# A change to a kernel

A Trainium2 kernel in raw Bass. Each change is traced through the code before it is run; then its result is given, and at the end why.

## The inputs

From the reference program:

~~~python
kernel_name = 'mk_adaln_attn_ffn_d1_seqx_r8_7fe160'
~~~

The reference program's inputs, by name, type and shape:

~~~text
x: float32 [128, 32, 512]
itok_B_0_15: int32 [128]
itok_B_8_3872: int32 [128]
L0_cond_weights: float32 [16, 32, 32]
L0_attn_Wq_c: float32 [192, 512]
L0_attn_bq_c: float32 [192]
L0_attn_Wq_up: float32 [6144, 192]
L0_attn_bq_up: float32 [6144]
L0_attn_Wkv_c: float32 [128, 512]
L0_attn_bkv_c: float32 [128]
L0_attn_Wkv_up: float32 [8192, 64]
L0_attn_bkv_up: float32 [8192]
L0_attn_Wo: float32 [512, 128]
L0_attn_bo: float32 [512]
L0_cond2_log_dt: float32 [32]
L0_cond2_C: float32 [32, 64, 2]
L0_cond2_log_A_real: float32 [32, 64]
L0_cond2_A_imag: float32 [32, 64]
L0_cond2_D: float32 [32]
L0_ffn_qweight: int32 [512, 384]
L0_ffn_weight_scale: float32 [512, 1]
L0_ffn_weight_zero_point: float32 [512, 1]
L0_ffn_bias: float32 [512]
~~~

## The kernel

This version passes the check below. Parts that the changes do not touch are left out, as marked.

~~~python
from contextlib import ExitStack
import math
import concourse.bass as bass
from concourse import mybir
F32 = mybir.dt.float32
F32R = mybir.dt.float32r
I32 = mybir.dt.int32
ALU = mybir.AluOpType
ACT = mybir.ActivationFunctionType
AX = mybir.AxisListType
P = 128
B, C, T = 128, 32, 512
NH = 32
# ... lines 14 to 17 left out
TT = T // P
QUADS = NH // 4
NPAIR = NH // 2
# ... lines 21 to 23 left out
ST = SB * C
HT = ST // 2
NS = B // SB
GH = NH // 2
GP = GH // 2
# ... lines 29 to 50 left out
def f(ap):
    return ap.bitcast(F32)
def exp_begun(dve, chain, x, k, poly):
    chain(dve.tensor_scalar(x, x, -87.0, 88.3, ALU.max, ALU.min))
    chain(dve.tensor_scalar(k, x, LOG2E, MAGIC, ALU.mult, ALU.add))
    chain(dve.tensor_scalar(k, k, MAGIC, None, ALU.subtract))
# ... lines 57 to 72 left out
def reduce_angle(dve, chain, theta, k):
    chain(dve.tensor_scalar(k, theta, INV_2PI, MAGIC, ALU.mult, ALU.add))
    chain(dve.tensor_scalar(k, k, MAGIC, None, ALU.subtract))
# ... lines 76 to 78 left out
    chain(dve.tensor_scalar(k, k, MAGIC, -2 * math.pi, ALU.subtract, ALU.mult))
# ... lines 80 to 92 left out
def build(nc, d, out):
    mem = Memory(nc)
    scratch_taps = [nc.dram_tensor(f"taps_scratch{n}", (C, KROW), F32, kind="Internal").ap() for n in range(3)]
    ps = mem.ctx.enter_context(nc.psum_tensor("ps", [P, 8, 512], F32))
# ... lines 97 to 104 left out
    row_stat = t("row_stat", [P, 4, 2 * GP])
# ... lines 106 to 133 left out
    q_high, q_low = ([t(f"q_{part}{n}", [P, ST], F32R, at=(q_at + (2 * k + n) * 2 * KB if n < 2 else h_at + 2 * k * KB))
# ... lines 135 to 137 left out
    m_high = t("m_high", [P, NPAIR, 3, P], F32R, at=m_at)
    m_low = t("m_low", [P, NPAIR, 3, P], F32R, at=m_at + 24 * KB)
    wvT_high = t("wvT_high", [P, NPAIR, P], F32R, at=wvT_at)
    wvT_low = t("wvT_low", [P, NPAIR, P], F32R, at=wvT_at + 8 * KB)
# ... lines 142 to 144 left out
    z_high = t("z_high", [P, 4, GP, P], F32R, at=zh_at)
    z_low = t("z_low", [P, 4, GP, P], F32R, at=zl_at)
    pT = t("pT", [P, 4, 2, GP, C], at=zl_at + 8 * KB)
    sc = t("sc", [P, 4, 2, GP, C], at=sc_at)
    pT_low = t("pT_low", [P, 4, 2, GP, C], F32R, at=sc_at)
    pT_high = t("pT_high", [P, 4, 2, GP, C], F32R, at=ph_at)
# ... lines 151 to 153 left out
    wq_rope = t("wq_rope", [P, NPAIR, QL], at=o_at)
# ... lines 155 to 191 left out
    R, RX = 6, 10
    sc_last = t("sc_last", [P, 4, 2, 2, 4, C], at=wcT_at)
    pT_low_last = t("pT_low_last", [P, 4, 2, 2, 4, C], F32R, at=wcT_at)
    pT_last = t("pT_last", [P, 4, 2, 4, C], at=h_at + 4 * KB)
    pT_high_last = t("pT_high_last", [P, 4, 2, 2, 4, C], F32R, at=ph_at)
    qw = t("qw", [P, TT, 3 * P], I32, at=wcT_at)
    un = t("un", [P, P, 4], I32, at=wcT_at + 6 * KB)
    mask = t("mask", [P, TT, B], at=wcT_at + 8 * KB)
    len_i = t("len_i", [P, B], I32, at=wcT_at + 10 * KB)
    len_f = t("len_f", [P, B], at=wcT_at + 10 * KB + 512)
    zp = t("zp", [P, TT], at=wcT_at + 11 * KB)
    wf = [t(f"wf{n}", [P, T], at=at) for n, at in enumerate((h_at + 4 * KB, h_at + 6 * KB, x_at + 2 * KB, wcT_at))]
    wo_raw = t("wo_raw", [P, TT, VH], at=x_at)
    woT_high = t("woT_high", [VH, T], F32R, at=x_at + 2 * KB)
    zr = t("zr", [P, TT], at=wcT_at + 11 * KB + 64)
    wfT_a = t("wfT_a", [P, TT, HALF], F32R, at=m_at)
    wfT_b = t("wfT_b", [P, TT, HALF + 2], F32R, at=m_at + 4 * KB)
    s_row = t("s_row", [P, T], at=m_at + 8 * KB + 32)
    z_row = t("z_row", [P, T], at=m_at + 32 * KB)
    c_row = t("c_row", [P, T], at=m_at + 34 * KB)
    x_s = [t(f"x_s{n}", [B, T], at=(m_at + (24 + 2 * n) * KB if n < 4 else m_at + (28 + 2 * n) * KB if n < 6 else
                                    zh_at + (2 * n - 12) * KB)) for n in range(RX)]
    toep_high = [t(f"toep_high{n}", [P, T], F32R, at=m_at + (12 + 2 * n) * KB) for n in range(R)]
    toep_low = [t(f"toep_low{n}", [P, T], F32R, at=(q_at + 2 * n * KB if n < 4 else h_at + (2 * n - 8) * KB))
                for n in range(R)]
    toep_far = [t(f"toep_far{n}", [P, P], at=at) for n, at in enumerate(
        (m_at + 10 * KB + 64, m_at + 10 * KB + 576, m_at + 10 * KB + 1088, mix_at, mix_at + 512, m_at + 32 * KB))]
    bo = t("bo", [P, T], at=m_at + 40 * KB)
    fb = t("fb", [P, T], at=m_at + 42 * KB)
    woT_low = t("woT_low", [VH, T], F32R, at=m_at + 44 * KB)
    x1 = [t(f"x1_{n}", [B, T], at=qt_at + n * 2 * KB) for n in range(2)]
    o_high = [t(f"o_high{n}", [VH, 4, B], F32R, at=qt_at + (4 + 2 * n) * KB) for n in range(2)]
    o_low = [t(f"o_low{n}", [VH, 4, B], F32R, at=qt_at + (8 + 2 * n) * KB) for n in range(2)]
    x1T_high = [t(f"x1T_high{n}", [P, TT, B], F32R, at=qt_at + 12 * KB + 2560 * n) for n in range(2)]
    x1T_low = [t(f"x1T_low{n}", [P, TT, B], F32R, at=qt_at + 17 * KB + 2560 * n) for n in range(2)]
    x1T_far = [t(f"x1T_far{n}", [P, B], at=qt_at + 22 * KB + 512 * n) for n in range(2)]
    y = [t(f"y{n}", [P, TT, B], at=zl_at + 2 * n * KB) for n in range(2)]
    y_high = [t(f"y_high{n}", [P, TT, B], F32R, at=zl_at + (4 + 2 * n) * KB) for n in range(2)]
    y_low = [t(f"y_low{n}", [P, TT, B], F32R, at=qt_at + (24 + 2 * n) * KB) for n in range(2)]
    y_sum = [t(f"y_sum{n}", [B, 1], at=wcT_at + 11 * KB + 128 + 32 * n) for n in range(2)]
    res = [t(f"res{n}", [B, T], at=(qt_at + (28 + 2 * n) * KB if n < 2 else m_at + 46 * KB)) for n in range(3)]
    weight_names = ("wc_in wq_in0 wq_in1 wk_in wv_in bias_in cond_in ident_ready const_ready wcT_ready wcT_high_done "
                    "wcT_done lat_ready lat_done fold_ready fold_high fold_done wvT_ready wvT_high_done wvT_done "
                    "cond_step row_ready blocks_ready mix_ready delta_ready chosen_ready chooser_ready first_mix bq_turned bq_copied bias_ready bias_done mb_done "
                    "c_zero x1_loaded").split()
    attention_names = ("x_loaded c_loaded h_ready h_high_done h_low_done q_ready kv_ready "
                       "qca_ready q_high_done q_crossed q_done q_copied kv_done ct_ready ct_high_done ct_done t_ready qt_done s_ready s_taken "
                       "max_done sub_done exp_done sum_done inv_done norm_done turn_done ph_done pl_done z_ready "
                       "zh_done zl_done out_done o_done qt_last").split()
    taps_names = ("ssm_in step ssm_const zero_ready sin_go sin_done par_ready par_turned parT_done turn_go turn_sin "
                  "decay_go decay_done pool_step gf_ready taps_ready taps_done taps_stored").split()
    ffn_names = "ffn_in wo_in len_in one_ready row_in wf_ready wfT_ready wfT_done c_done oh_early ol_early woT_ready woT_high_done woT_done".split()
    channel_names = ("bias2_in xb_done oh_done ol_done a_ready x1_done x1b_done b_ready x1T_far_done x1T_high_done x1T_done conv_ready y_done "
                     "yh_done yl_done yl_last f_half res_half f_ready f_scaled sum_taken f_rested res_done").split()
    s = {n: mem.sem(n) for n in weight_names + attention_names + taps_names + ffn_names + channel_names}
    gather_in = [mem.sem(f"gather_in{n}") for n in range(2)]
    ring_x = [mem.sem(f"ring_x{n}") for n in range(RX)]
    ring_toep = [mem.sem(f"ring_toep{n}") for n in range(R)]
    stored = [mem.sem(f"stored{n}") for n in range(3)]
    BT, BS, BZ, BO, BX = 0, 2, 4, 6, 7
    ZBANK = ((BZ, BZ + 1), (BT, BT + 1), (BS, BS + 1), (BX, BZ))
    FOLD_BANK = (BT, BS)
    CHOSEN_BANK = (BZ + 1, BX)
    SBANK = (BT, BT + 1, BS, BS + 1)
    LAT_BANK = (BO, BX) + (BO,) * (QUADS - 2)
    TURN_BANK = (BS,) + (BZ,) * (QUADS - 1)
    MIX_BANK = (BT, BS)
    FFN_BANK = (BX, BZ, BZ + 1, BX)
    LAST_SBANK = (BS, BS + 1, BZ, BZ + 1)
# ... lines 261 to 266 stand in the diff
    pT_two = lambda m_: pT_last[:, 2 * m_:2 * m_ + 2].rearrange("p n b a c -> p n (b a c)")
    two_of = lambda tile, u, m_: tile[:, 2 * m_:2 * m_ + 2, u - LAST].rearrange("p n b a c -> p n (b a c)")
    EARLY = B - SB
    by_h = lambda n, hs: parT[:, n, hs].unsqueeze(2).unsqueeze(3).broadcast_to([P, HC, 4, LA])
    by_l = lambda tile: tile[:].rearrange("p (x c) -> p x c", x=4).unsqueeze(1).broadcast_to([P, HC, 4, LA])
    th_of = lambda hs: theta[:, hs, :].rearrange("p h (x c) -> p h x c", x=4)
    def x_arrived(i):
        return s[("x_loaded", "x1_loaded")[i % 2]], 16 * (i // 2 + 1)
    def mix_of(i):
        return mix if i % 2 == 0 else mix_first if i == 1 else mix_odd
    x_v = d["x"].rearrange("(g b) c t -> (b c) g t", b=4)
    def tiles(tile):
        return tile[:].rearrange("b (t j) -> b t j", t=TT)
    def backwards(tile):
        return tiles(tile)[:, :, ::-1]
    with nc.Block() as block:
        @block.sync
        def _(sp):
            wq_c, wkv_c = d["L0_attn_Wq_c"], d["L0_attn_Wkv_c"]
            sp.dma_start(wc_raw[:, 0, :], wq_c[0:P, :]).then_inc(s["wc_in"], 16)
            sp.dma_start(wc_raw[0:64, 1, :], wq_c[P:QL, :]).then_inc(s["wc_in"], 16)
            sp.dma_start(wc_raw[64:P, 1, :], wq_c[0:64, :]).then_inc(s["wc_in"], 16)
            sp.dma_start(wc_raw[:, 2, :], wkv_c).then_inc(s["wc_in"], 16)
            sp.dma_start(x_in[0][:], x_v[:, 0:2, :]).then_inc(s["x_loaded"], 16)
            wkv = d["L0_attn_Wkv_up"].rearrange("(h n) c -> n h c", h=NH)
            sp.dma_start(wk[:], wkv[0:NOPE]).then_inc(s["wk_in"], 16)
            sp.dma_start(x_in[1][:], x_v[:, 2:4, :]).then_inc(s["x1_loaded"], 16)
            wq = d["L0_attn_Wq_up"].rearrange("(h n) c -> n h c", h=NH)
            for n in range(2):
                hs = slice(n * NH // 2, (n + 1) * NH // 2)
                pairs = slice(n * NPAIR // 2, (n + 1) * NPAIR // 2)
                arrived = (s["wq_in0"], s["wq_in1"])[n]
                sp.dma_start(wq_nope[:, hs, 0:QL], wq[0:NOPE, hs]).then_inc(arrived, 16)
                for e in range(2):
                    sp.dma_start(wq_rope[64 * e:64 * e + 64, pairs, :],
                                 wq[NOPE:QH, n * NH // 2 + e:(n + 1) * NH // 2:2]).then_inc(arrived, 16)
            sp.dma_start(wv[:], wkv[NOPE:NOPE + VH]).then_inc(s["wv_in"], 16)
            sp.wait_ge(s["zero_ready"], 1)
            for n in range(3):
                sp.dma_start(scratch_taps[n][:, 0:KPAD], zero[:]).then_inc(s["taps_stored"], 16)
            def load_x(i):
                sp.wait_ge(s["h_ready"], 2 * i - 2)
                sp.dma_start(x_in[i % 2][:], x_v[:, 2 * i:2 * i + 2, :]).then_inc(x_arrived(i)[0], 16)
            def load_latent(k):
                sp.wait_ge(s["ct_done"], k + 1)
                if k >= 1:
                    sp.wait_ge(s["z_ready"], 8 * k)
                else:
                    sp.wait_ge(s["c_zero"], 1)
                for b in range(4):
                    for half in range(2):
                        row = 64 * (b % 2) + 32 * half
                        sp.dma_start(f(c_tok[row:row + 32, :, b // 2:8:2, 64 * half:64 * half + 64]),
                                     f(ctok[32 * b:32 * b + 32, :, :, :])).then_inc(s["c_loaded"], 16)
            load_x(2)
            load_x(3)
            load_latent(0)
            for k in range(2, NS):
                load_x(2 * k)
                load_latent(k - 1)
                if k == 5:
                    sp.wait_ge(s["taps_done"], 5)
                    for n, part in enumerate((taps_high, taps_low, taps)):
                        sp.dma_start(scratch_taps[n][:, KPAD:KPAD + T].rearrange("h (a c) -> a h c", a=LA),
                                     f(part) if n < 2 else part).then_inc(s["taps_stored"], 16)
                load_x(2 * k + 1)
            sp.wait_ge(s["kv_ready"], NS)
            sp.dma_start(qw[:], d["L0_ffn_qweight"].rearrange("(t n) k -> n t k", n=P)).then_inc(s["ffn_in"], 16)
            sp.dma_start(zp[:], d["L0_ffn_weight_zero_point"].rearrange("(t n) a -> n (t a)", n=P),
# ... lines 336 to 357 left out
            def load(c):
                sp.wait_ge(s["conv_ready"], c - R + 1)
# ... lines 360 to 385 left out
        def _(pool):
# ... lines 387 to 458 left out
            def prob_low(u, n):
                pool.wait_ge(s["ph_done"], 4 * u + n + 1)
                pool.tensor_tensor(flat(pT_low[:, n]), flat(pT[:, n]), f(flat(pT_high[:, n])), ALU.subtract).then_inc(s["pl_done"], 1)
            def prob_low_two(u, m_):
                pool.wait_ge(s["ph_done"], 4 * u + 2 * m_ + 2)
                pool.tensor_tensor(two_of(pT_low_last, u, m_), pT_two(m_), f(two_of(pT_high_last, u, m_)),
                                   ALU.subtract).then_inc(s["pl_done"], 2)
# ... lines 466 to 504 left out
            chain(pool.tensor_scalar(c_row[:], c_row[:], MAGIC, None, ALU.subtract))
            chain(pool.tensor_tensor(c_row[:], c_row[:], z_row[:], ALU.subtract))
# ... lines 507 to 511 left out
            pool.tensor_tensor(o_low[0][:, :, 0:EARLY], o_sum[:, 0:4, 0:EARLY], f(o_high[0][:, :, 0:EARLY]),
                               ALU.subtract).then_inc(s["ol_early"], 1)
# ... lines 514 to 519 left out
            for c in range(C + LAG):
# ... lines 521 to 524 left out
                if 0 <= c - 2 < C - 1:
# ... lines 526 to 529 left out
                    pool.tensor_tensor(y_low[q][:], y[q][:], f(y_high[q][:]), ALU.subtract).then_inc(s["yl_done"], 1)
# ... lines 531 to 533 left out
        def _(pe):
# ... lines 535 to 562 left out
            def project_ab(k):
                for tt in range(TT):
                    mm = three(ps[:, BX, :], wcT_high[:, tt, 0, :], wcT_low[:, tt, 0, :], h_high[:, :, tt, :],
# ... lines 566 to 619 left out
            def values_weights(n):
# ... lines 621 to 626 left out
                for p in range(4 * n, 4 * n + 4):
                    mm = pe.transpose(ps[:, BX, (p % 4) * P:(p % 4 + 1) * P],
# ... lines 629 to 637 left out
            def fold(u, j0, j1):
# ... lines 639 to 652 left out
                def by_high(j):
# ... lines 654 to 663 left out
                    for c in (0, 2, 1):
                        if c == 1 and g == 0 and j == 0:
                            pe.wait_ge(s["q_crossed"], 2 * k + 2)
                        both(j, m_high, q_high, c, start=(c == 0))
                        both(j, m_low, q_high, c)
                def by_low(j):
                    if g == 0 and j == 0:
                        pe.wait_ge(s["q_done"], 2 * k + 2)
                    both(j, m_high, q_low, 0)
                    both(j, m_high, q_low, 2)
                    if g == 0 and j == 0:
                        pe.wait_ge(s["q_copied"], 2 * k + 2)
                    both(j, m_high, q_low, 1, stop=True)
# ... lines 677 to 729 left out
            def values_last(n):
                if n == 0:
                    pe.wait_ge(s["s_taken"], 4 * NU + 4)
                if n == 3:
                    pe.wait_ge(s["zl_done"], 8 * LAST + 1)
                    pe.wait_ge(s["woT_done"], 1)
# ... lines 736 to 760 left out
            def output(u, n):
# ... lines 762 to 768 left out
                for a in (2 * n, 2 * n + 1):
                    p = GP * g + a
                    mm = three(ps[:, BO, :], wvT_high[:, p, :], wvT_low[:, p, :],
                               z_high[:, :, a, :], z_low[:, :, a, :], p == 0, p == NPAIR - 1)
                if n == 3:
                    mm.then_inc(s["out_done"], 1)
            def output_last(half):
                pe.wait_ge(s["zl_done"], 8 * LAST + 4 * half + 4)
                for a in range(GP):
                    p = GP + a
                    part = lambda tile: tile[:, 2 * half:2 * half + 2, a, :]
                    mm = three(ps[:, BO, HALF * half:HALF * half + HALF], wvT_high[:, p, :], wvT_low[:, p, :],
                               part(z_high), part(z_low), False, half == 1 and a == GP - 1)
                if half == 1:
                    mm.then_inc(s["out_done"], 1)
            def tap_products(n):
# ... lines 785 to 789 left out
                for h in range(16 * n, 16 * n + 16):
                    mm = pe.matmul(ps[0:LA, BX, (h % 16) * LC:(h % 16 + 1) * LC], g_t[:, h, :],
# ... lines 792 to 802 left out
            def turned_wo():
                pe.wait_ge(s["wo_in"], 16)
                pe.wait_ge(s["zl_done"], 8 * LAST)
                for n in range(TT):
                    mm = pe.transpose(ps[:, BX, n * P:(n + 1) * P], wo_raw[:, n, :], ident[:])
# ... lines 808 to 833 left out
            project_ab(0)
            pe.wait_ge(s["wk_in"], 16)
            products(0)
            project_kv(0)
            turned_weights(0)
            products(1)
            products(2)
            turned_weights(1)
            for g in range(4):
                fold(0, 4 * g, 4 * g + 4)
                products(g + 3)
                turned_weights(g + 2)
                values_weights(g)
            products(7)
            for n in range(4):
                scores(0, n)
            turn_latent(0)
            for u in range(1, LAST):
                for j in range(4):
                    fold(u, 4 * j, 4 * j + 4)
                    if u == 1 and j < 2:
                        turned_weights(6 + j)
                if u == 1:
                    turned_par()
                for n in range(4):
                    values(u - 1, n)
                for n in range(4):
                    scores(u, n)
                if u % 2 == 0:
                    turn_latent(u // 2)
                output(u - 1, 0)
                if u == LAST - 1:
                    turned_ffn(0)
                i = u + 1
                if u % 2 == 1 and i < 2 * NS:
                    mixed_x(i)
                    mixed_x(i + 1)
                    output(u - 1, 1)
                    output(u - 1, 2)
                    project_ca(i // 2)
                    project_ab(i // 2)
                    project_kv(i // 2)
                    output(u - 1, 3)
                else:
                    output(u - 1, 1)
                    if u == 8:
                        tap_products(0)
                    if u == LAST - 1:
                        turned_ffn(1)
                    output(u - 1, 2)
                    if u == LAST - 1:
                        turned_ffn(2)
                    output(u - 1, 3)
                    if u == LAST - 1:
                        turned_ffn(3)
                    if u == 8:
                        tap_products(1)
            for j in range(2):
                fold(LAST, 4 * j, 4 * j + 4)
            values_late(0)
            for n in range(4):
                scores_half(0, n)
            for n in range(1, 4):
                values_late(n)
            fold(LAST, 8, 12)
            turned_wo()
            fold(LAST, 12, 16)
            output(LAST - 1, 0)
            for n in range(4):
# ... lines 903 to 908 stand in the diff
                output_last(half)
            def attention_out(c):
                q, g, j = c % 2, (c // 4) % 2, c % 4
                pe.wait_ge(s["ol_done"], c // 4 + 1)
                if c < 4:
                    pe.wait_ge(s["ol_early"], 1)
                if c == 0:
                    pe.wait_ge(s["woT_done"], 1)
                    pe.wait_ge(s["zl_done"], 8 * NU)
                if c >= 2:
                    pe.wait_ge(s["x1_done"], c - 1)
                a = ps[:, q, :]
                pe.matmul(a, o_high[g][:, j, :], woT_high[:], start=True, stop=False)
                pe.matmul(a, o_high[g][:, j, :], woT_low[:], start=False, stop=False)
                pe.matmul(a, o_low[g][:, j, :], woT_high[:], start=False, stop=True).then_inc(s["a_ready"], 1)
            def turned(c):
                q = c % 2
                pe.wait_ge(s["x1_done"], c + 1)
                if c >= 2:
                    pe.wait_ge(s["x1T_done"], c - 1)
                else:
                    pe.wait_ge(s["s_taken"], 4 * NU + 4)
                for t_ in range(TT):
                    mm = pe.transpose(ps[:, 2 + q, t_ * P:(t_ + 1) * P], x1[q][:, t_ * P:(t_ + 1) * P], ident[:])
                mm.then_inc(s["b_ready"], 1)
            def convolved(c):
                q = c % 2
                pe.wait_ge(s["x1T_done"], c + 1)
                pe.wait_ge(s["x1T_far_done"], c + 1)
                pe.wait_ge(ring_toep[c % R], 48 * (c // R + 1))
                if c >= 2:
                    pe.wait_ge(s["y_done"], c - 1)
                for e in range(TT - 1):
                    rows = slice(e * P, (e + 1) * P)
                    high, low = (tile[q][:, 0:TT - e, :].rearrange("p t b -> p (t b)") for tile in (x1T_high, x1T_low))
                    three(ps[:, 4 + q, e * P:T], toep_high[c % R][:, rows], toep_low[c % R][:, rows], high, low, e == 0, False)
                mm = pe.matmul(ps[:, 4 + q, (TT - 1) * P:T], toep_far[c % R][:], x1T_far[q][:], start=False, stop=True)
                mm.then_inc(s["conv_ready"], 1)
            def projected(c):
                q, bank = c % 2, f_bank(c)
                pe.wait_ge(s["yl_done"], c + 1)
                if c == C - 2:
                    pe.wait_ge(s["x1T_done"], C)
                elif 1 <= c < C - 2:
                    pe.wait_ge(s["res_done"], c)
                else:
                    pe.wait_ge(s["o_done"], 2 * NS)
                    pe.wait_ge(s["woT_done"], 1)
                    pe.wait_ge(s["one_ready"], 1)
                for k in range(TT):
                    for part in (y_high[q], y_low[q]):
                        first, last = k == 0 and part is y_high[q], k == TT - 1 and part is y_low[q]
                        pe.matmul(ps[:, bank, 0:HALF], part[:, k, :], wfT_a[:, k, :], start=first, stop=last)
                        mm = pe.matmul(ps[:, bank + 1, 0:HALF + 2], part[:, k, :], wfT_b[:, k, :], start=first, stop=last)
                mm.then_inc(s["f_ready"], 1)
            def projected_last():
                q, bank = (C - 1) % 2, f_bank(C - 1)
                pe.wait_ge(s["yl_last"], 1)
                pe.wait_ge(s["x1_done"], C)
                for n, (weights, width) in enumerate(((wfT_b, HALF + 2), (wfT_a, HALF))):
                    for k in range(TT):
                        for part in (y_high[q], y_low[q]):
                            mm = pe.matmul(ps[:, bank + 1 - n, 0:width], part[:, k, :], weights[:, k, :],
                                           start=(k == 0 and part is y_high[q]), stop=(k == TT - 1 and part is y_low[q]))
                    mm.then_inc(s["f_half"], 1)
# ... lines 974 to 983 stand in the diff
        @block.scalar
        def _(act):
            col = lambda ap: ap.rearrange("(p a) -> p a", a=1)
            act.dma_start(cond_all[:], d["itok_B_0_15"].partition_broadcast(P)).then_inc(s["cond_in"], 16)
            act.dma_start(cond_w[:], d["L0_cond_weights"].rearrange("(k s) c e -> (s c) k e", k=4)).then_inc(s["cond_in"], 16)
            act.dma_start(bq_raw[:], d["L0_attn_bq_up"].rearrange("(h n) -> h n", h=NH)).then_inc(s["bias_in"], 16)
            act.dma_start(bkv_raw[:], d["L0_attn_bkv_up"].rearrange("(h n) -> h n", h=NH)).then_inc(s["bias_in"], 16)
            act.dma_start(bq_c[:, 0:1], col(d["L0_attn_bq_c"][0:P])).then_inc(s["bias_in"], 16)
            act.dma_start(bq_c[0:64, 1:2], col(d["L0_attn_bq_c"][P:QL])).then_inc(s["bias_in"], 16)
            act.dma_start(bq_c[64:P, 1:2], col(d["L0_attn_bq_c"][0:64])).then_inc(s["bias_in"], 16)
            act.dma_start(bkv_c[:], col(d["L0_attn_bkv_c"])).then_inc(s["bias_in"], 16)
            def mixed_high(i):
                for n in range(2):
                    act.wait_ge(s["h_ready"], 2 * i + n + 1)
                    act.copy(h_high[:, i % 2, 2 * n:2 * n + 2, :].rearrange("p a n -> p (a n)"),
                             ps[:, MIX_BANK[i % 2] + n, :]).then_inc(s["h_high_done"], 1)
            def projected_ca(k):
                if k == 0:
                    act.wait_ge(s["bias_in"], 16 * 6)
                act.wait_ge(s["qca_ready"], k + 1)
                act.activation(q_high[2][:], ps[:, BZ + 1, :], ACT.Identity,
                               bias=bq_c[:, 1:2]).then_inc(s["q_high_done"], 1)
                act.wait_ge(s["q_high_done"], 2 * k + 1)
                act.copy(q_high[1][64:P, :], f(q_high[2][0:64, :])).then_inc(s["q_crossed"], 1)
            def projected_ab(k):
                act.wait_ge(s["q_ready"], k + 1)
                act.activation(q_high[0][:], ps[:, BX, :], ACT.Identity,
                               bias=bq_c[:, 0:1]).then_inc(s["q_high_done"], 1)
                act.wait_ge(s["q_high_done"], 2 * k + 2)
                act.copy(q_high[1][0:64, :], f(q_high[0][64:P, :])).then_inc(s["q_crossed"], 1)
            def projected_kv(k):
                act.wait_ge(s["kv_ready"], k + 1)
                act.activation(kv[:], ps[:, BZ, :], ACT.Identity, bias=bkv_c[:, 0:1]).then_inc(s["kv_done"], 1)
            def latent(k):
                act.wait_ge(s["ct_ready"], k + 1)
                if k >= 1:
                    act.wait_ge(s["c_loaded"], 128 * k)
                act.copy(ctok[:, 0, :, :].rearrange("p g c -> p (g c)"), ps[:, BZ + 1, 0:4 * KVL]).then_inc(s["ct_high_done"], 1)
            def lat_taken(g):
                act.wait_ge(s["lat_ready"], g + 1)
                if g >= 2:
                    act.wait_ge(s["fold_ready"], g - 1)
                act.copy(lat[g % 2][:], ps[:, LAT_BANK[g], 0:2 * QL + 2].rearrange("p (a c) -> p a c", a=2)[:, :, 0:QL]
                         ).then_inc(s["lat_done"], 1)
            def weights_high(g):
                act.wait_ge(s["fold_ready"], g + 1)
                act.copy(m_high[:, 2 * g:2 * g + 2].rearrange("p a c n -> p a (c n)"),
                         ps[:, TURN_BANK[g]:TURN_BANK[g] + 2, 0:3 * P]).then_inc(s["fold_high"], 1)
            def angle_sin(c):
                act.wait_ge(s["turn_go"], c + 1)
                act.activation(theta[:, HC * c:HC * c + HC, :], theta[:, HC * c:HC * c + HC, :],
                               ACT.Sin).then_inc(s["turn_sin"], 1)
            def decay_exp(c):
                act.wait_ge(s["decay_go"], c + 1)
                act.activation(turns, turns, ACT.Exp).then_inc(s["decay_done"], 1)
            def fold(u, j0, j1):
                if u == 0 and j0 == 0:
                    act.wait_ge(s["wcT_ready"], 3)
                    act.wait_ge(s["taps_stored"], 48)
                    act.wait_ge(s["bias_done"], 2)
                for j in range(j0, j1):
                    h = GH * (u % 2) + j
                    if j == GH - 1 and 1 <= u < LAST:
                        continue
                    if u < 2 and j % 4 == 0:
                        act.wait_ge(s["mb_done"], 2 * (h // 4) + 2)
                    act.wait_ge(s["t_ready"], GH * u + j + 1)
                    act.activation(qt[:, j, :], ps[:, FOLD_BANK[(j // 2) % 2] + j % 2, :], ACT.Identity,
                                   bias=m_bias[:, h:h + 1]).then_inc(s["qt_done"], 1)
# ... lines 1053 to 1067 left out
            def values(u, n):
# ... lines 1069 to 1074 left out
                for e in range(2):
                    act.copy(z_high[:, n].rearrange("p a (b e c) -> p e b a c", b=2, e=2)[:, e],
                             ps[:, banks[e], :].rearrange("p (b a c) -> p b a c", b=2, a=GP)
# ... lines 1078 to 1095 left out
            def wo_high():
                act.wait_ge(s["woT_ready"], 1)
                act.copy(woT_high[:], ps[:, BX, :]).then_inc(s["woT_high_done"], 1)
# ... lines 1099 to 1114 left out
            for g in range(4):
# ... lines 1116 to 1119 left out
                act.copy(wvT_high[:, 4 * g:4 * g + 4, :].rearrange("p a n -> p (a n)"),
                         ps[:, BX, :]).then_inc(s["wvT_high_done"], 1)
# ... lines 1122 to 1247 left out
            for c in range(C + LAG):
                if c % 4 == 1 and c // 4 + 1 < C // 4:
                    split(c // 4 + 1)
                if 0 <= c - 1 < C:
                    q = (c - 1) % 2
                    act.wait_ge(s["b_ready"], c)
                    if c - 1 >= 2:
                        act.wait_ge(s["conv_ready"], c - 2)
                    act.copy(x1T_far[q][:], ps[:, 2 + q, 0:P]).then_inc(s["x1T_far_done"], 1)
                    act.copy(x1T_high[q][:].rearrange("p t b -> p (t b)"), ps[:, 2 + q, :]).then_inc(s["x1T_high_done"], 1)
# ... lines 1258 to 1264 left out
        def _(dve):
            rows = lambda n: flat(sc[:, n]).rearrange("p (r c) -> p r c", c=C)
            stat = lambda n: row_stat[:, n, :]
            wide = lambda n: stat(n).unsqueeze(2).broadcast_to([P, 2 * GP, C])
# ... lines 1269 to 1273 left out
            def mixed_low(i):
                for n in range(2):
                    dve.wait_ge(s["h_high_done"], 2 * i + n + 1)
                    dve.tensor_tensor(h_low[:, i % 2, 2 * n:2 * n + 2, :].rearrange("p a n -> p (a n)"),
                                      ps[:, MIX_BANK[i % 2] + n, :],
                                      f(h_high[:, i % 2, 2 * n:2 * n + 2, :].rearrange("p a n -> p (a n)")),
                                      ALU.subtract).then_inc(s["h_low_done"], 1)
            def projected_ca(k):
                dve.wait_ge(s["q_high_done"], 2 * k + 1)
                dve.scalar_tensor_tensor(out=q_low[2][:], in0=ps[:, BZ + 1, :], scalar=bq_c[:, 1:2], in1=f(q_high[2][:]),
                                         op0=ALU.add, op1=ALU.subtract).then_inc(s["q_done"], 1)
                dve.wait_ge(s["q_done"], 2 * k + 1)
                dve.tensor_copy(q_low[1][64:P, :], f(q_low[2][0:64, :])).then_inc(s["q_copied"], 1)
            def projected_ab(k):
                dve.wait_ge(s["q_high_done"], 2 * k + 2)
                dve.scalar_tensor_tensor(out=q_low[0][:], in0=ps[:, BX, :], scalar=bq_c[:, 0:1], in1=f(q_high[0][:]),
                                         op0=ALU.add, op1=ALU.subtract).then_inc(s["q_done"], 1)
                dve.wait_ge(s["q_done"], 2 * k + 2)
                dve.tensor_copy(q_low[1][0:64, :], f(q_low[0][64:P, :])).then_inc(s["q_copied"], 1)
            def latent(k):
                dve.wait_ge(s["ct_high_done"], k + 1)
                dve.tensor_tensor(ctok[:, 1, :, :].rearrange("p g c -> p (g c)"), ps[:, BZ + 1, 0:4 * KVL],
                                  f(ctok[:, 0, :, :]).rearrange("p g c -> p (g c)"), ALU.subtract).then_inc(s["ct_done"], 1)
            def weights_low(g):
                dve.wait_ge(s["fold_high"], g + 1)
                pair = lambda tile: tile[:, 2 * g:2 * g + 2].rearrange("p a c n -> p a (c n)")
                dve.tensor_tensor(pair(m_low), ps[:, TURN_BANK[g]:TURN_BANK[g] + 2, 0:3 * P], f(pair(m_high)),
                                  ALU.subtract).then_inc(s["fold_done"], 1)
# ... lines 1302 to 1304 left out
            def below_max(u, n):
# ... lines 1306 to 1308 left out
                dve.tensor_tensor(rows(n), rows(n), wide(n), ALU.subtract).then_inc(s["sub_done"], 1)
# ... lines 1310 to 1320 left out
            def values(u, n):
                banks = LATE_ZBANK[n] if u == LAST - 1 else ZBANK[n]
                for e in range(2):
                    dve.wait_ge(s["zh_done"], 8 * u + 2 * n + e + 1)
                    part = lambda tile: tile[:, n].rearrange("p a (b e c) -> p e b a c", b=2, e=2)[:, e]
                    dve.tensor_tensor(part(z_low), ps[:, banks[e], :].rearrange("p (b a c) -> p b a c", b=2, a=GP),
                                      f(part(z_high)), ALU.subtract).then_inc(s["zl_done"], 1)
# ... lines 1328 to 1332 left out
            def angle_step(c, k):
# ... lines 1334 to 1342 left out
                if k == 3:
                    chain(dve.tensor_scalar(tu, tu, MAGIC, None, ALU.subtract))
# ... lines 1345 to 1352 left out
                if k == 9:
                    chain(dve.tensor_scalar(tu, tu, MAGIC, -2 * math.pi, ALU.subtract, ALU.mult))
# ... lines 1355 to 1367 left out
            def values_low(n):
                dve.wait_ge(s["wvT_high_done"], n + 1)
                dve.tensor_tensor(wvT_low[:, 4 * n:4 * n + 4, :].rearrange("p a n -> p (a n)"), ps[:, BX, :],
                                  f(wvT_high[:, 4 * n:4 * n + 4, :].rearrange("p a n -> p (a n)")),
                                  ALU.subtract).then_inc(s["wvT_done"], 1)
            def taps_taken(n):
                dve.wait_ge(s["taps_ready"], n + 1)
                dve.tensor_copy(taps[:, 16 * n:16 * n + 16, :],
                                ps[0:LA, BX, :].rearrange("a (h c) -> a h c", c=LC)).then_inc(s["taps_done"], 1)
            dve.wait_ge(s["cond_in"], 32)
            dve.wait_ge(s["delta_ready"], 8)
            for k in range(4):
                dve.tensor_scalar(chosen[:, k, :], cond_all[:, 0:16], float(4 * k), set_of[:, 0:1], ALU.subtract,
# ... lines 1381 to 1399 left out
            for b in range(4):
                rows_of = slice(32 * b, 32 * b + 32)
                dve.tensor_scalar(cond_f[rows_of, :], cond_all[rows_of, b:B:4], float(b), 32.0, ALU.subtract,
# ... lines 1403 to 1409 left out
            for m_ in range(2):
                dve.wait_ge(s["wcT_high_done"], m_ + 1)
                dve.tensor_tensor(wcT_low[:, :, m_, :], ps[:, BS + m_, :].rearrange("p (t n) -> p t n", t=TT),
                                  f(wcT_high[:, :, m_, :]), ALU.subtract).then_inc(s["wcT_done"], 1)
# ... lines 1414 to 1420 left out
            dve.tensor_tensor(wcT_low[:, :, 2, :], ps[:, BS + 2, :].rearrange("p (t n) -> p t n", t=TT),
                              f(wcT_high[:, :, 2, :]), ALU.subtract).then_inc(s["wcT_done"], 1)
# ... lines 1423 to 1457 left out
            chain(dve.tensor_tensor(t1[:], t1[:], t2[:], ALU.subtract))
# ... lines 1459 to 1468 left out
            chain(dve.tensor_tensor(w_re[:], t1[:], t2[:], ALU.subtract))
# ... lines 1470 to 1493 left out
            for u in range(1, LAST):
# ... lines 1495 to 1502 left out
                if u == LAST - 1:
# ... lines 1504 to 1506 left out
                    chain(dve.tensor_scalar(zr[:], zr[:], MAGIC, None, ALU.subtract))
                    pk = qw[:].rearrange("p t (g e) -> p t g e", e=3)
                    for k in range(TT):
# ... lines 1510 to 1513 left out
                        chain(dve.tensor_scalar(wf[k][:], un[:].rearrange("p g e -> p (g e)"), zr[:, k:k + 1],
                                                None, ALU.subtract))
# ... lines 1516 to 1547 left out
                if u == 8:
# ... lines 1549 to 1554 left out
                    dve.tensor_tensor(taps_low, taps, f(taps_high), ALU.subtract).then_inc(s["taps_done"], 1)
            dve.wait_ge(s["len_in"], 16)
            chain(dve.tensor_copy(len_f[:], len_i[:]))
            for k in range(TT):
                chain(dve.tensor_scalar(mask[:, k, :], len_f[:], l_pos[:, 0:1], float(P * k), ALU.subtract, ALU.is_gt))
            def two_rows(u, m_):
                return sc_last[:, 2 * m_:2 * m_ + 2, u - LAST].rearrange("p n b a c -> p n (b a) c")
            def two_stat(u, m_):
                return row_stat[:, 2 * m_:2 * m_ + 2, GP * (u - LAST):GP * (u - LAST + 1)]
            def two_wide(u, m_):
                return two_stat(u, m_).unsqueeze(3).broadcast_to([P, 2, GP, C])
            def take_two(u, m_):
                bank, col = LAST_SBANK[2 * m_], 256 * (u - LAST)
                dve.wait_ge(s["s_ready"], 4 * u + 2 * m_ + 2)
                dve.transpose(two_of(sc_last, u, m_), ps[:, bank:bank + 2, col:col + 256]).then_inc(s["s_taken"], 2)
            def below_two(u, m_):
                n = 4 * u + 2 * m_ + 2
                dve.wait_ge(s["s_taken"], n)
                dve.tensor_reduce(two_stat(u, m_), two_rows(u, m_), AX.X, ALU.max).then_inc(s["max_done"], 2)
                dve.wait_ge(s["max_done"], n)
                dve.tensor_tensor(two_rows(u, m_), two_rows(u, m_), two_wide(u, m_), ALU.subtract).then_inc(s["sub_done"], 2)
            def normalised_two(u, m_):
                n = 4 * u + 2 * m_ + 2
                dve.wait_ge(s["exp_done"], n)
                dve.tensor_reduce(two_stat(u, m_), two_rows(u, m_), AX.X, ALU.add).then_inc(s["sum_done"], 2)
                dve.wait_ge(s["sum_done"], n)
                dve.reciprocal(two_stat(u, m_), two_stat(u, m_)).then_inc(s["inv_done"], 2)
                dve.wait_ge(s["inv_done"], n)
                dve.tensor_tensor(two_rows(u, m_), two_rows(u, m_), two_wide(u, m_), ALU.mult).then_inc(s["norm_done"], 2)
                dve.wait_ge(s["norm_done"], n)
                if u == LAST and m_ == 0:
                    dve.wait_ge(s["wfT_ready"], TT)
                if u == NU:
                    dve.wait_ge(s["pl_done"], 4 * LAST + 2 * m_ + 2)
                dve.transpose(pT_two(m_), two_of(sc_last, u, m_)).then_inc(s["turn_done"], 2)
            take_two(LAST, 0)
            take_two(LAST, 1)
            below_two(LAST, 0)
            values(LAST - 1, 0)
            values(LAST - 1, 1)
            below_two(LAST, 1)
            values(LAST - 1, 2)
            values(LAST - 1, 3)
            normalised_two(LAST, 0)
            normalised_two(LAST, 1)
            dve.wait_ge(s["woT_high_done"], 1)
            dve.wait_ge(s["t_ready"], GH * NU)
            dve.tensor_tensor(woT_low[:], ps[:, BX, :], f(woT_high[:]), ALU.subtract).then_inc(s["woT_done"], 1)
            for m_ in range(2):
                take_two(NU, m_)
            for m_ in range(2):
                below_two(NU, m_)
            for m_ in range(2):
                normalised_two(NU, m_)
            for n in range(4):
                values(LAST, n)
            dve.wait_ge(s["oh_done"], 1)
            dve.scalar_tensor_tensor(out=o_low[0][:, :, EARLY:].rearrange("p c b -> p b c"),
                                     in0=ps[:, BO, :].rearrange("p (b c) -> p b c", b=SB)[:, :, 0:4],
                                     scalar=bv_sum[:, 0:1],
                                     in1=f(o_high[0][:, :, EARLY:]).rearrange("p c b -> p b c"), op0=ALU.add,
                                     op1=ALU.subtract).then_inc(s["ol_done"], 1)
            dve.wait_ge(s["c_done"], 1)
            def split(g):
                dve.wait_ge(s["oh_done"], g + 1)
                dve.tensor_tensor(o_low[g % 2][:], o_sum[:, 4 * g:4 * g + 4, :], f(o_high[g % 2][:]),
                                  ALU.subtract).then_inc(s["ol_done"], 1)
            for c in range(C + LAG):
                if c < C:
                    q = c % 2
                    dve.wait_ge(s["a_ready"], c + 1)
                    dve.wait_ge(s["xb_done"], c + 1)
                    if c >= 2:
                        dve.wait_ge(s["x1b_done"], c - 1)
                        dve.wait_ge(s["b_ready"], c - 1)
                    dve.tensor_tensor(backwards(x1[q]), ps[:, q, :].rearrange("b (t j) -> b t j", t=TT),
# ... lines 1631 to 1644 stand in the diff
                    if c - 2 >= 2:
                        dve.wait_ge(s["yl_done"], c - 3)
                    dve.tensor_tensor(y[q][:], ps[:, 4 + q, :].rearrange("p (t b) -> p t b", t=TT), mask[:],
                                      ALU.mult).then_inc(s["y_done"], 1)
                    if c - 2 == C - 1:
# ... lines 1650 to 1655 stand in the diff
                    dve.wait_ge(s["x1b_done"], k + 1)
                    if k >= 3:
                        dve.wait_ge(stored[k % 3], 16 * (k // 3))
                    bank = f_bank(k)
                    dve.tensor_copy(y_sum[k % 2][:], ps[:, bank + 1, HALF:HALF + 1]).then_inc(s["sum_taken"], 1)
                    two = lambda tile: tile[:].rearrange("b (a n) -> b a n", a=2)
                    acc = ps[:, bank:bank + 2, 0:HALF]
                    dve.tensor_tensor(acc, acc, two(s_row), ALU.mult).then_inc(s["f_scaled"], 1)
                    dve.wait_ge(s["sum_taken"], k + 1)
                    dve.wait_ge(s["f_scaled"], k + 1)
                    dve.scalar_tensor_tensor(out=acc, in0=two(c_row), scalar=y_sum[k % 2][:, 0:1],
                                             in1=acc, op0=ALU.mult, op1=ALU.add).then_inc(s["f_rested"], 1)
                    dve.wait_ge(s["f_rested"], k + 1)
                    dve.tensor_tensor(two(res[k % 3]), acc, two(x_s[k % RX]), ALU.add).then_inc(s["res_done"], 1)
            k = C - 1
            bank = f_bank(k)
            dve.wait_ge(s["x1b_done"], C)
            dve.wait_ge(stored[k % 3], 16 * (k // 3))
            dve.wait_ge(s["f_half"], 1)
            dve.tensor_copy(y_sum[k % 2][:], ps[:, bank + 1, HALF:HALF + 1]).then_inc(s["sum_taken"], 1)
            for n in range(2):
                cols = slice(HALF * (1 - n), HALF * (2 - n))
                acc = ps[:, bank + 1 - n, 0:HALF]
                dve.wait_ge(s["f_half"], n + 1)
                dve.tensor_tensor(acc, acc, s_row[:, cols], ALU.mult).then_inc(s["f_scaled"], 1)
                dve.wait_ge(s["sum_taken"], C)
                dve.wait_ge(s["f_scaled"], C + n)
                dve.scalar_tensor_tensor(out=acc, in0=c_row[:, cols], scalar=y_sum[k % 2][:, 0:1], in1=acc, op0=ALU.mult,
                                         op1=ALU.add).then_inc(s["f_rested"], 1)
                dve.wait_ge(s["f_rested"], C + n)
                dve.tensor_tensor(res[k % 3][:, cols], acc, x_s[k % RX][:, cols], ALU.add).then_inc(s["res_half"], 1)
    mem.free()
NAMES = ["x", "itok_B_0_15", "itok_B_8_3872", "L0_cond_weights", "L0_attn_Wq_c", "L0_attn_bq_c", "L0_attn_Wq_up",
         "L0_attn_bq_up", "L0_attn_Wkv_c", "L0_attn_bkv_c", "L0_attn_Wkv_up", "L0_attn_bkv_up", "L0_attn_Wo",
         "L0_attn_bo", "L0_cond2_log_dt", "L0_cond2_C", "L0_cond2_log_A_real", "L0_cond2_A_imag", "L0_cond2_D",
         "L0_ffn_qweight", "L0_ffn_weight_scale", "L0_ffn_weight_zero_point", "L0_ffn_bias"]
def kernel(**inputs):
    import numpy as np
    import concourse.bacc as bacc
    from concourse.bass_utils import run_bass_kernel_spmd
    nc = bacc.Bacc("TRN2", target_bir_lowering=False, num_devices=1)
    arrays, d = {}, {}
    for name in NAMES:
        a = np.ascontiguousarray(inputs[name])
        arrays[f"in_{name}"] = a
        d[name] = nc.dram_tensor(f"in_{name}", a.shape, mybir.dt.from_np(a.dtype), kind="ExternalInput").ap()
    out = nc.dram_tensor("out_0", (B, C, T), F32, kind="ExternalOutput").ap()
    build(nc, d, out)
    return run_bass_kernel_spmd(nc, [arrays], core_ids=[0]).results[0]["out_0"]
~~~

## The check

Each version is built for the chip and then run in the instruction-level simulator with its race detector on. The run must end, and the outputs must be finite and agree with the reference within bounds. A version can fail by a data race, a semaphore race, a deadlock, NaN or inf, wrong values, a read of memory that it has not written, or a refusal by the build. The simulator fills memory that was never written with NaN and refuses most reads of bytes that still belong to an earlier tile.

## Change 1, to the kernel above

~~~diff
--- before.py
+++ after.py
@@ -261,6 +261,7 @@
     LATE_ZBANK = ((BO, BX), (BS, BS + 1), (BZ, BZ + 1), (BO, BX))
     LAST = NU - 1
     LAG = 3
+    FILL = 16
     qt_count = lambda u, j: GH * u + j - max(0, min(u, LAST) - 1)
     f_bank = lambda c: 6 if c < C - 2 else 2 if c == C - 2 else 0
     flat = lambda ap: ap.rearrange("p b a n -> p (b a n)")
@@ -903,6 +904,9 @@
                 scores_half(1, n)
             for n in range(1, 4):
                 output(LAST - 1, n)
+            pe.wait_ge(s["woT_done"], 1)
+            for _ in range(FILL):
+                pe.matmul(ps[:, BX, :], m_high[:, NPAIR // 2, 0, :], q_high[0][:], start=True, stop=True)
             for n in range(4):
                 values_last(n)
             for half in range(2):
@@ -974,10 +978,10 @@
             for c in range(C + LAG):
                 if c < C:
                     attention_out(c)
+                if 0 <= c - 2 < C:
+                    convolved(c - 2)
                 if 0 <= c - 1 < C:
                     turned(c - 1)
-                if 0 <= c - 2 < C:
-                    convolved(c - 2)
                 if 0 <= c - 3 < C - 1:
                     projected(c - 3)
             projected_last()
@@ -1631,14 +1635,6 @@
                                       tiles(x_s[c % RX]), ALU.add).then_inc(s["x1_done"], 1)
                 if c % 4 == 1 and c // 4 + 1 < C // 4:
                     split(c // 4 + 1)
-                if 0 <= c - 1 < C:
-                    q = (c - 1) % 2
-                    dve.wait_ge(s["x1T_high_done"], c)
-                    if c - 1 >= 2:
-                        dve.wait_ge(s["conv_ready"], c - 2)
-                    dve.tensor_tensor(x1T_low[q][:].rearrange("p t b -> p (t b)"), ps[:, 2 + q, :],
-                                      f(x1T_high[q][:]).rearrange("p t b -> p (t b)"),
-                                      ALU.subtract).then_inc(s["x1T_done"], 1)
                 if 0 <= c - 2 < C:
                     q = (c - 2) % 2
                     dve.wait_ge(s["conv_ready"], c - 1)
@@ -1650,6 +1646,14 @@
                         dve.wait_ge(s["yh_done"], C)
                         dve.wait_ge(s["f_ready"], C - 2)
                         dve.tensor_tensor(y_low[q][:], y[q][:], f(y_high[q][:]), ALU.subtract).then_inc(s["yl_last"], 1)
+                if 0 <= c - 1 < C:
+                    q = (c - 1) % 2
+                    dve.wait_ge(s["x1T_high_done"], c)
+                    if c - 1 >= 2:
+                        dve.wait_ge(s["conv_ready"], c - 2)
+                    dve.tensor_tensor(x1T_low[q][:].rearrange("p t b -> p (t b)"), ps[:, 2 + q, :],
+                                      f(x1T_high[q][:]).rearrange("p t b -> p (t b)"),
+                                      ALU.subtract).then_inc(s["x1T_done"], 1)
                 if 0 <= c - 3 < C - 1:
                     k = c - 3
                     dve.wait_ge(s["f_ready"], k + 1)
~~~

### Trace

1. The hunks.
- Hunk 1 adds the constant `FILL = 16`.
- Hunk 2 adds on PE a wait `woT_done >= 1` and 16 matmuls into `ps[:, BX, :]` (bank 7), reading `m_high[:, 8, 0, :]` and `q_high[0]`, with no increment, between `output(LAST - 1, n)` and `values_last`.
- Hunk 3 puts `convolved(c - 2)` before `turned(c - 1)` on PE: banks 2+q and 4+q; `x1T_done`, `conv_ready`, `b_ready`.
- Hunks 4 and 5 move the DVE `x1T_low` block of channel c-1 behind the `y` block of channel c-2.

2. Are the filler operands legal and written? lhsT is [128,128] F32R, rhs is [P, ST] F32R, and the output is one bank. `project_ab` fills `ps[:, BX, :]` and ACT copies it whole into `q_high[0][:]`, so ST = 512. Both tiles were written earlier under these names by `weights_high` and `projected_ab`.

3. Is bank 7 free? `turned_wo` wrote it last. DVE reads it after `woT_high_done >= 1`, which follows the ACT read, and increments `woT_done`; the new wait closes both readers. The late values in BX were taken before `turned_wo` (`zl_done >= 8 * LAST`). No cycle arises: DVE reaches `woT_done` after `t_ready >= GH * NU`, from `fold(LAST, 12, 16)`, earlier on PE. `values_last(3)` writes BX later on the same engine, and the Trainium skill, "PSUM — Partial Sum Buffer", states that matmuls complete in program order. The open group in BO (bank 6) is untouched, since `start=True` clears bank 7 only.

4. Do the read bytes still hold these tiles? Pair 8, chunk 0 of `m_high` begins at 8·3·512 = 12288 bytes, so it covers m_at+12 KB to +12.5 KB. `toep_high[0]` lies at `m_at + 12 * KB`, 2 KB long. `toep_low[0]` lies at `q_at + 0`; `q_high[0]` with k = 0, n = 0 lies at q_at. Both filler operands overlap ring slot 0 of the Toeplitz tiles.

5. Who writes slot 0, and when? PE waits on `ring_toep[c % R] >= 48 * (c // R + 1)`: three DMAs per slot, matching high, low and far. `load(c)` shows `sp.wait_ge(s["conv_ready"], c - R + 1)`, which for c = 0 to 5 would be at most 0, so it cannot be what orders the first loads. The waits before the first loads are in lines left out (336 to 385).

6. What can those loads be ordered behind? In the passing code the last PE readers of `m_high` and `q_high` are the folds, which end with `t_ready = GH * NU`. The filler comes after `scores_half(1, n)` and `output(LAST - 1, n)`, and carries no increment. Only an increment from `values_last` or later (`z_ready`, `out_done`, `a_ready`) would stand behind it. No printed line ties the first loads to one of these. The ring of six exists so that loads run ahead. If the first load waits only for the folds, its DMA write and the filler reads are unordered. The filler also waits for `woT_done`, which comes after `t_ready = GH * NU` and after the DVE softmax work, so a DMA released by `t_ready` may have landed by then and the bytes would belong to `toep_high[0]`. This suspicion stays open.

7. The reordered loop, checked for a cycle. DVE iteration c: `x1_done` = c+1, then wait `conv_ready >= c-1`, `y_done` = c-1, then wait `x1T_high_done >= c`, `x1T_done` = c. PE iteration c: `convolved(c-2)` needs `x1T_done >= c-1`, given in DVE iteration c-1, which needs `turned(c-2)` from PE iteration c-1.
- c = 1: `turned(0)` needs `x1_done >= 1`; ACT copies; DVE gives `x1T_done` = 1.
- c = 2: `convolved(0)` needs 1, met; `turned(1)` needs `x1_done >= 2`.
- c = 10: `convolved(8)` needs `x1T_done` 9 and `y_done` 7, both from earlier DVE iterations; `turned(9)` needs `x1T_done >= 8`.
- c = 32: `convolved(30)`, `turned(31)`, `x1T_done` = 32. At c = 33, `projected(30)` needs 32, already given.
No cycle forms.

8. Hazards of the reorder. Every wait moved with its block. `x1T_low[q]` of channel c-1 was last read by `convolved(c-3)`, closed by `conv_ready >= c-2`. Bank 2+q is rewritten by `turned` only after `x1T_done >= c-1`. Bank 4+q waits on `y_done`. The `yl_last` block at c = 33 needs `f_ready >= 30`, given at PE iteration 32. Each of these semaphores keeps its single producer, so counts are unchanged.

9. Weighing. The reorder and the bank 7 writes close. The riskiest accesses are the filler reads at m_at+12 KB and q_at, which alias `toep_high[0]` and `toep_low[0]` with no printed order against their DMA loads. The deciding SP wait is not printed, so a pass remains possible if it follows `values_last`. Otherwise the reads meet an unordered DMA write, which ranks first as a data race, with a refused read of another tile's bytes second. The forecast is a data race.

Verdict before the run: it fails with a data race (chance of passing: 42 in 100).

### Result

The version failed with a data race.

~~~text
RaceCondition: Single-core race (core 0)
READ(q_high0_68) without proper synchronization with prior op WRITE(toep_low0_171) that updates ring_toep0 to 32, but this READ only waited on ring_toep0 >= 0. The prior op is SDMA packets on HWDGE queue of SP (qSPDynamicHW) engines 0,1,2,3,4,5,6,7,8,9,10,11,12,13,14,15 (#111 on engine 0).
Prior Instruction I-361 :  SP DMACopy out=[dt.float32@toep_low0_171_set:[[512, 128], [1, 384]]] in=[dt.float32@taps_scratch1_set:[[1, 128], [1, 384]]] queue=qSPDynamicHW mode=Copy oob_is_err=True cce_op=AluOpType.bypass single_packet=False ant_dge_precooked=True  update:S[ring_toep0]+=16
Current Instruction I-6641 :  PE Matmult wait:S[woT_done]>=1 out=[dt.float32@ps_set+3584:[[4096, 128], [1, 512]]] in=[dt.float32r@q_high0_68_set:[[512, 128], [1, 512]], dt.float32r@m_high_76_set+3072:[[6144, 128], [1, 128]]] start_tensor_calc=True stop_tensor_calc=True tile_size=(128, 128) tile_position=(0, 0) 
~~~

## Trying a fix

Steps 4 to 6 found it: I-6641, the filler, reads `q_high0_68`, while I-361 writes `toep_low0_171` and raises `ring_toep0` to 32. `m_high` aliases `toep_high[0]` too. Both operands need bytes live past `woT_done`; `woT_high` has them and keeps SP prefetching.

~~~diff
--- before.py
+++ after.py
@@ -907,5 +907,5 @@
             pe.wait_ge(s["woT_done"], 1)
             for _ in range(FILL):
-                pe.matmul(ps[:, BX, :], m_high[:, NPAIR // 2, 0, :], q_high[0][:], start=True, stop=True)
+                pe.matmul(ps[:, BX, :], woT_high[:, 0:P], woT_high[:], start=True, stop=True)
             for n in range(4):
                 values_last(n)
~~~

`woT_high` is written by ACT before `woT_high_done`, DVE waits for that before raising `woT_done`, and `attention_out(0)` reads it behind the same wait. It stays live through all channels, so no load may overwrite it. The copy from a whole bank makes it 128 by 512, so the shapes hold, and no count changes. The remaining risk is a fault in the reordered loop that the race hid; its waits appear closed, so a pass is favoured. Chance of passing: 88 in 100.

The patched version passed the check.

The run bears out the prediction: with both operands in `woT_high` the patched version passed in the simulator; it was not run on a chip. The patch cures the fault, since the filler now reads bytes that `attention_out` still needs, and it adds no wait. It gives up only the original operands; the 16 matmuls stay, and so does the reordered loop, which no run tested alone. The SP waits before the slot 0 load are in left-out lines, but the message names that load as the prior op, so it can run ahead of the filler.

## Why change 1 failed

The rule comes from the message: a read needs proper synchronization with a DMA write of the same bytes, here through a semaphore. The printed `conv_ready >= c - R + 1` would be −5 for c = 0, so it cannot be what orders the first load. Before the change the last printed PE readers of `q_high` were the folds, likely protected by an SP wait that is not printed.

On a chip the overlap is real, but the filler's product goes to bank 7 and no printed line reads it, so outputs are likely unharmed; the next writer of BX is not printed (not run).

The trace in hindsight. Step 4 decided it, with `q_high[0]` and `toep_low[0]` both at `q_at`, and step 6 added that the filler has no order against the loads. Steps 5 and 6 rested on left-out SP lines; the result settles that the slot 0 load is unordered with the filler. The second overlap, `m_high` on `toep_high[0]`, is not the pair that the message reports, and the patched version drops that read as well. The patched version keeps the reordered loops, consistent with steps 7 and 8 in the simulator.

To carry over. When an access is added in a kernel that places tiles by hand with `at=`, such as this filler matmul, compute each operand's byte range and compare it with every other tile that shares any of those bytes, above all ring slots that DMAs fill ahead. Where they overlap, the new access needs an order with the writes of the other tile. An operand is still live where the same engine reads its present contents afterwards with no rewrite in between.
